# A change to a kernel

A Trainium2 kernel in raw Bass. Each change is traced through the code before it is run; then its result is given, and at the end why.

## The inputs

The reference program's inputs, by name, type and shape:

~~~text
x: float32 [32, 64, 256]
cond_1024: float32 [32, 256]
L0_cond_W_q: float32 [256, 256]
L0_cond_b_q: float32 [256]
L0_cond_W_kv: float32 [256, 512]
L0_cond_b_kv: float32 [512]
L0_cond_no_op_k: float32 [1, 16, 1, 16]
L0_cond_no_op_v: float32 [1, 16, 1, 16]
L0_cond_W_proj: float32 [256, 256]
L0_cond_b_proj: float32 [256]
L0_ffn_router_w: float32 [256, 8]
L0_ffn_router_b: float32 [8]
L0_ffn_w1: float32 [8, 256, 1024]
L0_ffn_b1: float32 [8, 1024]
L0_ffn_w2: float32 [8, 1024, 256]
L0_ffn_b2: float32 [8, 256]
L1_cond_gate_w: float32 [768, 4]
L1_cond_gate_b: float32 [4]
L1_cond_time_w: float32 [256, 8]
L1_cond_time_b: float32 [8]
L1_cond_ew1: float32 [4, 256, 1024]
L1_cond_eb1: float32 [4, 1024]
L1_cond_ew2: float32 [4, 1024, 256]
L1_cond_eb2: float32 [4, 256]
L1_cond_sw1: float32 [256, 1024]
L1_cond_sb1: float32 [1024]
L1_cond_sw2: float32 [1024, 256]
L1_cond_sb2: float32 [256]
L1_ffn_Wr: float32 [256, 8]
L1_ffn_br: float32 [8]
L1_ffn_W1: float32 [8, 256, 1024]
L1_ffn_b1: float32 [8, 1024]
L1_ffn_W2: float32 [8, 1024, 256]
L1_ffn_b2: float32 [8, 256]
L2_cond_Wx: float32 [256, 256]
L2_cond_Wh: float32 [256, 256]
L2_cond_b: float32 [256]
L2_ffn_Wr: float32 [256, 8]
L2_ffn_W1: float32 [8, 256, 1024]
L2_ffn_b1: float32 [8, 1024]
L2_ffn_W2: float32 [8, 1024, 256]
L2_ffn_b2: float32 [8, 256]
L3_cond_w_q: float32 [256, 256]
L3_cond_b_q: float32 [256]
L3_cond_w_k: float32 [256, 256]
L3_cond_b_k: float32 [256]
L3_cond_w_v: float32 [256, 256]
L3_cond_b_v: float32 [256]
L3_cond_w_o: float32 [256, 256]
L3_cond_b_o: float32 [256]
L3_cond_w_f1: float32 [256, 1024]
L3_cond_b_f1: float32 [1024]
L3_cond_w_f2: float32 [1024, 256]
L3_cond_b_f2: float32 [256]
L3_cond_w_ada: float32 [256, 1536]
L3_cond_b_ada: float32 [1536]
L3_ffn_w_gate: float32 [704, 256]
L3_ffn_w_up: float32 [704, 256]
L3_ffn_w_down: float32 [256, 704]
~~~

## The kernel

This version passes the check below. Parts that the changes do not touch are left out, as marked.

~~~python
from contextlib import ExitStack
import numpy as np
import concourse.bass as bass
from concourse import mybir
ALU = mybir.AluOpType
ACT = mybir.ActivationFunctionType
F32 = mybir.dt.float32
BF16 = mybir.dt.bfloat16
I32 = mybir.dt.int32
U32 = mybir.dt.uint32
AX = mybir.AxisListType
P = 128
B = 32
S = 64
D = 256
N = B * S
NT = N // P
KC = D // P
F = 1024
FC = F // P
BLK = 512
NB = N // BLK
TPB = BLK // P
# ... lines 24 to 27 left out
        self.eng, self.sem, self.n = eng, sem, 0
# ... lines 29 to 32 left out
class Sems:
    def __init__(self, nc):
        self.nc, self.stack, self.taken, self.kept = nc, ExitStack(), [], ExitStack()
    def __call__(self, name):
        self.taken.append(self.stack.enter_context(self.nc.semaphore(name)))
        return self.taken[-1]
    def of_pool_dma(self, name):
        return self.kept.enter_context(self.nc.semaphore(name))
# ... lines 41 to 51 left out
        self.stack, self.taken = ExitStack(), []
# ... lines 53 to 59 left out
def setup_phase(nc, sem, st, x, cond):
# ... lines 61 to 63 left out
    with nc.sbuf_tensor("cond_rows", [B, D], F32) as cond_rows, \
            nc.psum_tensor("cond_ps", [P, KC, B], F32) as cond_ps, nc.Block() as block:
# ... lines 66 to 99 left out
def turn_phase(nc, sem, st, tag, src, dst):
    turned, kept = sem(tag + "_turned"), sem(tag + "_kept")
    with nc.psum_tensor(tag + "_ps", [P, 8, 4, P], F32) as ps, nc.Block() as block:
# ... lines 103 to 123 left out
def l0_cond_phase(nc, sem, st, srcT, dstT, W_q, b_q, W_kv, b_kv, no_op_k, no_op_v, W_proj, b_proj):
    with ExitStack() as mem:
# ... lines 126 to 148 left out
        w_in = sem("l0_w_in")
# ... lines 150 to 171 left out
        def _(pe):
# ... lines 173 to 186 left out
            def turn(b):
                for c in range(KC):
                    g = b * KC + c
                    pe.wait_ge(att_done, (b + 1) * TPB)
                    if g >= 2:
                        pe.wait_ge(attT_kept, g - 1)
                    for j in range(TPB):
                        last = pe.transpose(t_ps[:, g % 2, j, :], att[:, b * TPB + j, c * P:(c + 1) * P], st.ident[:, :])
                    last.then_inc(att_turned, 1)
# ... lines 196 to 211 left out
        def _(act):
# ... lines 213 to 231 left out
            for b in range(NB):
                if b + 1 < NB:
                    keep_turned(b + 1)
                for c in range(KC):
                    act.wait_ge(out_made, b * KC + c + 1)
                    act.activation(dstT[:, c, b * BLK:(b + 1) * BLK], o_ps[:, c, :], ACT.Identity,
                                   bias=bp[:, c:c + 1]).then_inc(out_kept, 1)
            act.wait_ge(out_kept, KC * NB)
        @block.vector
        def _(dve):
# ... lines 242 to 263 left out
            for j in range(2):
                dve.tensor_tensor(sc[:, j, :, :], sc[:, j, :, :], top[:, :, :], ALU.subtract).then_inc(shifted, 1)
# ... lines 266 to 288 left out
def split_products(pe, out, lhs, rhs, first, last):
    for i, (a, b) in enumerate(((0, 0), (0, 1), (1, 0))):
        ins = pe.matmul(out, lhs[a], rhs[b], start=(first and i == 0), stop=(last and i == 2))
    return ins
def moe_phase(nc, sem, st, tag, srcT, acc, gates, experts, func):
    E = sum(w1.shape[0] for w1, _, _ in experts)
# ... lines 295 to 297 left out
    CREDIT = 4
    names = "b_in b_turned b_kept b1_set src_hi src_split up_done act_done hi_done h_ready y_done y_free w_in w_hi w_split".split()
    b_in, b_turned, b_kept, b1_set, src_hi, src_split, up_done, act_done, hi_done, h_ready, y_done, y_free, w_in, w_hi, w_split = (
        sem(f"{tag}_{x}") for x in names)
    with ExitStack() as mem:
        sb = lambda name, shape, dt=F32: mem.enter_context(nc.sbuf_tensor(f"{tag}_{name}", shape, dt))
        w1s = [[sb(f"w1_{i}{x}", [P, KC, F], F32R) for x in ("hi", "lo")] for i in range(2)]
        w2s = [[sb(f"w2_{i}{x}", [P, FC, D], F32R) for x in ("hi", "lo")] for i in range(2)]
        xs = [sb(f"x_{x}", [P, KC, N], F32R) for x in ("hi", "lo")]
        hs = [sb(f"h_{x}", [P, FC, BLK], F32R) for x in ("hi", "lo")]
        hf = sb("hf", [P, CREDIT, BLK])
        b1T = sb("b1T", [P, E * FC])
        b1 = [sb(f"b1{i}", [P, FC]) for i in range(2)]
        w1_raw = srcT[:, 0, :].rearrange("p (c f) -> p c f", c=KC)
        w2_raw = srcT[:, 1, :].rearrange("p (c d) -> p c d", c=FC)
        w1_first = hf[:, :, :].rearrange("p a b -> p (a b)").rearrange("p (c f) -> p c f", c=KC)
        first_in = [sem(f"{tag}_first_in{i}") for i in (1, 2)]
        h_ps = mem.enter_context(nc.psum_tensor(tag + "_h_ps", [P, CREDIT, BLK], F32))
        y_ps = mem.enter_context(nc.psum_tensor(tag + "_y_ps", [P, 2, TPB, D], F32))
        block = mem.enter_context(nc.Block())
        def load(sp, W1, W2, e, nth):
            sp.wait_ge(w_split, 2 * nth)
            sp.dma_start(w1_raw, W1[e].rearrange("(c p) f -> p c f", p=P)).then_inc(w_in, 16)
            sp.dma_start(w2_raw, W2[e].rearrange("(c p) d -> p c d", p=P)).then_inc(w_in, 16)
        @block.sync
        def _(sp):
            W1, _, W2 = experts[0]
            sp.dma_start(w1_first, W1[0].rearrange("(c p) f -> p c f", p=P)).then_inc(first_in[0], 16)
            row = 0
            for _, bias, _ in experts:
                n = bias.shape[0] * FC
                sp.dma_start(st.b1rows[row:row + n, :], bias.rearrange("e (c p) -> (e c) p", p=P)).then_inc(b_in, 16)
                row += n
            sp.wait_ge(src_split, 2)
            sp.dma_start(w2_raw, W2[0].rearrange("(c p) d -> p c d", p=P)).then_inc(first_in[1], 16)
# ... lines 333 to 337 left out
        def _(pool):
            pool.wait_ge(src_hi, 2)
            pool.tensor_tensor(xs[1][:, 1, :], srcT[:, 1, :], xs[0][:, 1, :].bitcast(F32), ALU.subtract).then_inc(src_split, 1)
            pool.wait_ge(w_hi, 2)
            pool.tensor_tensor(w2s[0][1][:, :, :], w2_raw, w2s[0][0][:, :, :].bitcast(F32), ALU.subtract).then_inc(w_split, 1)
            def split(e, buf):
                pool.wait_ge(w_hi, 2 * e + 2)
                pool.tensor_tensor(w1s[buf][1][:, :, :], w1_raw, w1s[buf][0][:, :, :].bitcast(F32), ALU.subtract).then_inc(w_split, 1)
                pool.tensor_tensor(w2s[buf][1][:, :, :], w2_raw, w2s[buf][0][:, :, :].bitcast(F32), ALU.subtract).then_inc(w_split, 1)
# ... lines 347 to 351 left out
        def step(pe, n, j, expert):
            buf, blk = (j // NB) % 2, j % NB
            if j % NB == 0:
                pe.wait_ge(w_split, expert * 2 + 1)
            for f in range(FC):
                pe.wait_ge(act_done, n * FC + (f + 1))
                for k in range(KC):
                    last = split_products(pe, h_ps[:, f % CREDIT, :], [w[:, k, f * P:(f + 1) * P] for w in w1s[buf]],
                                          [x[:, k, blk * BLK:(blk + 1) * BLK] for x in xs], k == 0, k == KC - 1)
                last.then_inc(up_done, 1)
            if j % NB == 0:
                pe.wait_ge(w_split, expert * 2 + 2)
            for tt in range(TPB):
                if tt % 2 == 0:
                    pe.wait_ge(y_free, n * TPB + (tt + 2))
                for f in range(FC):
                    if tt == 0:
                        pe.wait_ge(h_ready, n * FC + (f + 1 + CREDIT))
                    last = split_products(pe, y_ps[:, j % 2, tt, :], [h[:, f, tt * P:(tt + 1) * P] for h in hs],
                                          [w[:, f, :] for w in w2s[buf]], f == 0, f == FC - 1)
                if tt % 2 == 1:
                    last.then_inc(y_done, 2)
        @block.tensor
        def _(pe):
            pe.wait_ge(b_in, 16 * len(experts))
            pe.transpose(h_ps[:, CREDIT - 1, 0:E * FC], st.b1rows[0:E * FC, :], st.ident[0:E * FC, 0:E * FC]).then_inc(b_turned, 1)
            pe.wait_ge(b_kept, 1)
# ... lines 379 to 384 left out
        def activate(act, n, j, expert):
            buf = (j // NB) % 2
            if j % NB == 0:
                act.activation(b1[buf][:, :], b1T[:, bass.ds(expert * FC, FC)], ACT.Copy).then_inc(b1_set, 1)
                act.wait_ge(b1_set, expert + 1)
            for f in range(FC):
                act.wait_ge(up_done, n * FC + (f + 1))
                act.wait_ge(h_ready, n * FC + (f + 1))
                act.activation(hf[:, f % CREDIT, :], h_ps[:, f % CREDIT, :], func, bias=b1[buf][:, f:f + 1]).then_inc(act_done, 1)
        @block.scalar
        def _(act):
            act.wait_ge(b_turned, 1)
            act.activation(b1T[:, :], h_ps[:, CREDIT - 1, 0:E * FC], ACT.Copy).then_inc(b_kept, 1)
            act.activation(xs[0][:, 0, :], srcT[:, 0, :], ACT.Copy).then_inc(src_hi, 1)
            act.wait_ge(b_kept, 1)
            act.sem_inc(act_done, CREDIT)
# ... lines 401 to 406 left out
        def _(dve):
            dve.tensor_copy(xs[0][:, 1, :], srcT[:, 1, :]).then_inc(src_hi, 1)
            dve.sem_inc(y_free, 2 * TPB)
            dve.sem_inc(h_ready, CREDIT)
            dve.wait_ge(src_hi, 2)
            dve.tensor_tensor(xs[1][:, 0, :], srcT[:, 0, :], xs[0][:, 0, :].bitcast(F32), ALU.subtract).then_inc(src_split, 1)
            dve.wait_ge(first_in[0], 16)
            dve.tensor_copy(w1s[0][0][:, :, :], w1_first).then_inc(w_hi, 1)
            dve.wait_ge(w_hi, 1)
            dve.tensor_tensor(w1s[0][1][:, :, :], w1_first, w1s[0][0][:, :, :].bitcast(F32), ALU.subtract).then_inc(w_split, 1)
            dve.wait_ge(first_in[1], 16)
            dve.tensor_copy(w2s[0][0][:, :, :], w2_raw).then_inc(w_hi, 1)
            def weights_hi(e, buf):
                dve.wait_ge(w_in, e * 32)
                dve.tensor_copy(w1s[buf][0][:, :, :], w1_raw).then_inc(w_hi, 1)
                dve.tensor_copy(w2s[buf][0][:, :, :], w2_raw).then_inc(w_hi, 1)
            def split(n):
                for f in range(FC):
                    dve.wait_ge(act_done, n * FC + (f + 1 + CREDIT))
                    dve.tensor_copy(hs[0][:, f, :], hf[:, f % CREDIT, :]).then_inc(hi_done, 1)
                    dve.wait_ge(hi_done, n * FC + (f + 1))
                    dve.tensor_tensor(hs[1][:, f, :], hf[:, f % CREDIT, :], hs[0][:, f, :].bitcast(F32),
                                      ALU.subtract).then_inc(h_ready, 1)
            def add(n, j, expert):
                for tt in range(TPB):
                    t = (j % NB) * TPB + tt
                    dve.wait_ge(y_done, n * TPB + (tt - tt % 2 + 2))
                    dve.scalar_tensor_tensor(out=acc[:, t, :], in0=y_ps[:, j % 2, tt, :],
                                             scalar=gates[:, t, bass.ds(expert, 1)], in1=acc[:, t, :],
                                             op0=ALU.mult, op1=ALU.add).then_inc(y_free, 1)
            with dve.Fori(0, looped) as p:
                for j in range(2 * NB):
                    n = p * (2 * NB) + j
                    split(n)
                    if j == 1:
                        weights_hi(2 * p + 1, 1)
                    if j == NB + 1:
                        weights_hi(2 * p + 2, 0)
                    add(n, j, p * 2 + j // NB)
            for j in range(rest * NB):
                n = looped * 2 * NB + j
                split(n)
                if j == 1 and rest == 2:
                    weights_hi(E - 1, 1)
                add(n, j, looped * 2 + j // NB)
            dve.wait_ge(y_free, (E * NB + 2) * TPB)
ROW = D + 8
PADS = BLK
def dispatch_phase(nc, sem, st, tag, srcT, rows, sums):
    NS = PADS // P
    with ExitStack() as mem:
# ... lines 458 to 472 left out
        names = "c0 c1 chain turned kept gates_in mask_in pos_made key_made hot_made hot_used rows_made stored".split()
# ... lines 474 to 493 left out
        def _(sp):
            sp.dma_start(sums[0:N, :].rearrange("(t p) d -> p t d", p=P), st.res[:, :, :]).then_inc(stored, 16)
            sp.wait_ge(c1, 6)
            sp.dma_start(sums[N:N + PADS, :].rearrange("(t p) d -> p t d", p=P), zero[:, :, 0:D]).then_inc(stored, 16)
            sp.dma_start(rows[N:N + PADS, :].rearrange("(t p) d -> p t d", p=P), zero[:, :, :]).then_inc(stored, 16)
            sp.wait_ge(kept, NT // 2)
            sp.wait_ge(gates_in, 1)
            sp.dma_start(rows[0:N, :].rearrange("(t p) d -> p t d", p=P), tok[:, :, :]).then_inc(stored, 16)
            sp.wait_ge(stored, 64)
        @block.tensor
        def _(pe):
# ... lines 505 to 515 left out
            for e in range(E8):
                for t in range(NT):
                    n = e * NT + t
                    pe.wait_ge(hot_made, n + 1)
                    pe.matmul(row_ps[:, e * NS * 3:(e + 1) * NS * 3], hot[:, n % HOTS, :],
                              grouped[:, e, t, :, :].rearrange("p j k -> p (j k)"), start=(n == 0), stop=(t == NT - 1),
                              skip_group_check=True).then_inc(hot_used, 1)
# ... lines 523 to 531 left out
        def _(dve):
# ... lines 533 to 536 left out
            dve.tensor_tensor(prior[:, :, :], running[:, :, :], st.mask[:, :, :], ALU.subtract).then_inc(mask_in, 1)
# ... lines 538 to 547 left out
            for j in range(NS):
                for k in range(3):
                    last = dve.tensor_tensor(grouped[:, :, :, j, k], in_group[:, j, :, :], bc(numberf[:, :, k], 1, E8), ALU.mult)
            link(last)
            for n in range(E8 * NT):
                if n >= HOTS:
                    dve.wait_ge(hot_used, n - HOTS + 1)
                dve.tensor_scalar(hot[:, n % HOTS, :], places[:, :], place[:, n // NT, n % NT:n % NT + 1], None,
                                  ALU.is_equal).then_inc(hot_made, 1)
            dve.wait_ge(rows_made, 1)
            got = row_ps[:, 0:E8 * NS * 3].rearrange("p (e j k) -> p e j k", e=E8, k=3)
            link(dve.tensor_scalar(row[:, :, :], got[:, :, :, 1], float(P), None, ALU.mult))
            link(dve.tensor_tensor(row[:, :, :], row[:, :, :], got[:, :, :, 0], ALU.add))
# ... lines 561 to 572 stand in the diff
    HB = 4
    with ExitStack() as mem:
        sb = lambda name, shape, dt=F32: mem.enter_context(nc.sbuf_tensor(f"{tag}_{name}", shape, dt))
        w1s = [[sb(f"w1_{i}{x}", [P, KC, F], F32R) for x in ("hi", "lo")] for i in range(2)]
        w2s = [[sb(f"w2_{i}{x}", [P, FC, D], F32R) for x in ("hi", "lo")] for i in range(2)]
        xs = [sb(f"x_{x}", [P, KC, slots], F32R) for x in ("hi", "lo")]
        hs = [sb(f"h_{x}", [P, FC, slots], F32R) for x in ("hi", "lo")]
        hf = sb("hf", [P, HB, slots])
# ... lines 581 to 599 stand in the diff
        @block.gpsimd
        def _(pool):
            def gather(e):
                for j, (_, r) in enumerate(tiles):
                    if e >= 3:
                        pool.wait_ge(scaled, (e - 3) * J + j + 1)
# ... lines 606 to 629 stand in the diff
        def _(pe):
            pe.wait_ge(b_in, 16)
            pe.transpose(h_ps[:, 0, 0:E8 * FC], st.b1rows[:, :], st.ident[0:E8 * FC, 0:E8 * FC]).then_inc(b_turned, 1)
            pe.wait_ge(b_kept, 1)
            def turn(e):
                if e >= 1:
                    pe.wait_ge(x_ready, e)
                for j, (a, r) in enumerate(tiles):
                    pe.wait_ge(gathered[(e % 3) * J + j], 16 * (e // 3 + 1))
# ... lines 639 to 648 stand in the diff
                        pe.wait_ge(act_done, n - HB + 1)
                    for k in range(KC):
# ... lines 651 to 669 stand in the diff
            act.activation(b1T[:, :], h_ps[:, 0, 0:E8 * FC], ACT.Copy).then_inc(b_kept, 1)
            act.wait_ge(b_kept, 1)
            def rows_hi(e):
                act.wait_ge(x_turned, e + 1)
                act.activation(xs[0][:, :, :], x_ps[:, :, 0:slots], ACT.Copy).then_inc(x_hi, 1)
            rows_hi(0)
            for e in range(E8):
# ... lines 677 to 682 stand in the diff
                                   bias=b1T[:, n:n + 1]).then_inc(act_done, 1)
                if e + 1 < E8:
# ... lines 685 to 716 stand in the diff
        self.res = sb("res", [P, NT, D])
        self.cT = sb("cT", [P, KC, N])
        self.cT2 = sb("cT2", [P, KC, N])
        self.ident = sb("ident", [P, P])
        self.ones = sb("ones", [P, P])
        self.tri = sb("tri", [P, P])
        self.sel = sb("sel", [B, N])
        self.condT = sb("condT", [P, KC, B])
        self.b1rows = sb("b1rows", [FC * 8, P])
        self.gates = sb("gates", [P, NT, 8])
        self.mask = sb("mask", [P, 8, NT])
        self.slot_row = stack.enter_context(nc.sbuf_tensor("slot_row", [P, 8, 4], U32))
        self.ada = sb("ada", [B, 6 * D])
        self.res_loaded = sem("res_loaded")
E8 = 8
CAPACITY = -(-N * 5 // (E8 * 4))
CHOSEN = N * 2 // E8
class Router:
    def __init__(self, nc, sem, mem, tag, biased):
# ... lines 736 to 738 left out
        self.bias = sb("bias", [P, E8])
# ... lines 740 to 743 left out
        self.w_in, self.logits_made = sem(tag + "_w_in"), sem(tag + "_logits_made")
# ... lines 745 to 747 left out
    def load(self, sp, W, b):
        sp.dma_start(self.w[:, :, :], W.rearrange("(c p) e -> p c e", p=P)).then_inc(self.w_in, 16)
        if b is not None:
            sp.dma_start(self.bias[:, :], b.partition_broadcast(P)).then_inc(self.w_in, 16)
# ... lines 752 to 758 left out
    def logits(self, dve, link):
# ... lines 760 to 764 left out
        link(dve.tensor_tensor(self.g[:, :, :], made, bc(self.bias[:, :], 1, NT), ALU.add))
        return self.g[:, :, :]
    def softmax(self, dve, link):
# ... lines 768 to 770 left out
        dve.tensor_tensor(g, logits, bc(row, 2, E8), ALU.subtract).then_inc(self.shifted, 1)
# ... lines 772 to 779 left out
    def prefix_inputs(self, dve, link, mask, notfirst, running, prior):
        flat = lambda ap: ap.rearrange("p e t -> p (e t)")
        link(dve.tensor_tensor_scan(flat(running), flat(notfirst), flat(mask), 0.0, ALU.mult, ALU.add))
        dve.tensor_tensor(prior, running, mask, ALU.subtract).then_inc(self.mask_made, 1)
# ... lines 784 to 792 left out
def l0_router_phase(nc, sem, st, srcT, W, b):
    with ExitStack() as mem:
# ... lines 795 to 798 left out
        before = sb("before", [P, E8, E8])
# ... lines 800 to 822 left out
        def _(dve):
# ... lines 824 to 835 left out
            link(dve.tensor_scalar(running[:, :, :], r.pos(), float(CAPACITY) + 0.5, None, ALU.is_lt))
            link(dve.tensor_tensor(st.mask[:, :, :], mask[:, :, :], running[:, :, :], ALU.mult))
            link(dve.tensor_tensor(st.gates[:, :, :], r.g[:, :, :], by_tile(st.mask[:, :, :]), ALU.mult))
def l1_router_phase(nc, sem, st, srcT, W, b):
    STEPS, THRESH = 25, 1e-9
    MIDS = 3
    with ExitStack() as mem:
# ... lines 843 to 858 left out
        def _(dve):
# ... lines 860 to 864 left out
            link(dve.tensor_tensor(width[:, :], width[:, :], lo[:, :], ALU.subtract))
            for m in range(MIDS):
                dve.tensor_scalar(quarters[:, m, :], width[:, :], 0.25 * (m + 1), None, ALU.mult)
            link(dve.tensor_tensor(diff[:, :, :], xs[:, :, :], bc(lo[:, :], 2, E8), ALU.subtract))
# ... lines 869 to 874 left out
            with dve.Fori(0, STEPS // 2) as i:
# ... lines 876 to 881 left out
                then(dve.tensor_tensor(diffs[:, :, :, :], bc(xs[:, :, :], 1, MIDS), bc(mid[:, :, :], 3, E8), ALU.subtract))
# ... lines 883 to 896 left out
            link(dve.tensor_tensor(diff[:, :, :], xs[:, :, :], bc(lower, 2, E8), ALU.subtract))
# ... lines 898 to 979 left out
def bias2_phase(nc, sem, st, tag, gates, E, acc, b2s, fresh=False):
    in_, turned, kept = sem(tag + "_in"), sem(tag + "_turned"), sem(tag + "_kept")
    made, added = sem(tag + "_made"), sem(tag + "_added")
    with nc.sbuf_tensor(tag + "_b2", [E, D], F32) as b2, \
            nc.sbuf_tensor(tag + "_gT", [E, N], F32) as gT, \
            nc.psum_tensor(tag + "_g_ps", [P, NB, BLK], F32) as g_ps, \
            nc.psum_tensor(tag + "_y_ps", [P, 4, 512], F32) as y_ps, nc.Block() as block:
# ... lines 987 to 993 left out
        def _(pe):
# ... lines 995 to 998 left out
            for t in range(NT):
# ... lines 1000 to 1002 left out
                pe.matmul(y_ps[:, t % 4, 0:D], gT[:, t * P:(t + 1) * P], b2[:, :], start=True, stop=True).then_inc(made, 1)
# ... lines 1004 to 1009 left out
        def _(dve):
            for t in range(NT):
                dve.wait_ge(made, t + 1)
                if fresh:
                    dve.tensor_copy(acc[:, t, :], y_ps[:, t % 4, 0:D]).then_inc(added, 1)
# ... lines 1015 to 1028 left out
        above, equal, before = sb("above", [B, E4, E4]), sb("equal", [B, E4, E4]), sb("before", [B, E4, E4])
# ... lines 1030 to 1032 left out
        w_in, cst, silu_done = sem("g1_w_in"), sem("g1_const"), sem("g1_silu_done")
# ... lines 1034 to 1121 left out
HID = 704
# ... lines 1123 to 1137 left out
class Quant:
# ... lines 1139 to 1141 left out
        self.scale, self.inv = sb("scale", [P, self.nb]), sb("inv", [P, self.nb])
        self.a, self.low, self.high = (sb(x, [P, self.nb, QB]) for x in ("a", "low", "high"))
    def __call__(self, dve, link, x, out):
        scale, a, low = self.scale[:, :], self.a[:, :, :], self.low[:, :, :]
# ... lines 1146 to 1152 left out
class QuantWeights:
# ... lines 1154 to 1158 left out
        self.w_in, self.rounded, self.stored, self.chain = (sem(f"qw_{x}") for x in ("w_in", "rounded", "stored", "chain"))
    def load(self, sp):
        w_gate, w_up, w_down = self.w
        split, off = HID // P, HID % P
        gu, w_in = self.gu, self.w_in
# ... lines 1164 to 1181 left out
def l2_cond_phase(nc, sem, st, srcT, dstT, Wx, Wh, b, later_weights):
    with ExitStack() as mem:
        rounding = QuantWeights(nc, sem, mem, *later_weights)
        sb = lambda name, shape, dt=F32: mem.enter_context(nc.sbuf_tensor("n2_" + name, shape, dt))
        wx, wh, bias = sb("wx", [P, KC, D]), sb("wh", [P, KC, D]), sb("bias", [P, KC])
        GS = BLK // B
        GROUPS = S // GS
        sums = [[mem.enter_context(nc.psum_tensor(f"n2_sums{i}{c}", [P, BLK], F32)) for c in range(KC)] for i in range(2)]
        w_in = sem("n2_w_in")
# ... lines 1191 to 1239 left out
        def _(act):
            act.wait_ge(w_in, 48)
            for s in range(S):
                for c in range(KC):
                    act.wait_ge(made[c], s + 1)
                    act.activation(dst[:, c, :, s], sums[s // GS % 2][c][:, s % GS * B:(s % GS + 1) * B], ACT.Tanh,
                                   bias=bias[:, c:c + 1]).then_inc(kept[c], 1)
# ... lines 1247 to 1253 left out
def clip_factor(dve, link, sqrt_sem, nth, n2, n, f, scale=1.0):
# ... lines 1255 to 1265 left out
        w_in, made, kept, raised = sem("ada_w_in"), sem("ada_made"), sem("ada_kept"), sem("ada_raised")
# ... lines 1267 to 1372 left out
def l3_linear_phase(nc, sem, st, tag, src, fac, ws, bs, dst, n2, width):
    K = src.shape[2] // P
    M = dst.shape[2]
    cut = [(a, min(a + 512, M)) for a in range(0, M, 512)]
    nparts = M // width
    with ExitStack() as mem:
        sb = lambda name, shape: mem.enter_context(nc.sbuf_tensor(f"{tag}_{name}", shape, F32))
        w, bias, srcT, sq = sb("w", [P, K, M]), sb("bias", [P, M]), sb("srcT", [P, 2, K, P]), sb("sq", [P, 2, M])
        t_ps = mem.enter_context(nc.psum_tensor(tag + "_t_ps", [P, 2, max(K, 4), P], F32))
        o_ps = mem.enter_context(nc.psum_tensor(tag + "_o_ps", [P, 2, len(cut), 512], F32))
        w_in, turned, kept, made = (sem(f"{tag}_{x}") for x in ("w_in", "turned", "kept", "made"))
# ... lines 1384 to 1394 left out
        def _(pe):
            def turn(t):
                if t >= 2:
                    pe.wait_ge(kept, t - 1)
                for k in range(K):
                    last = pe.transpose(t_ps[:, t % 2, k, :], src[:, t, k * P:(k + 1) * P], st.ident[:, :])
                last.then_inc(turned, 1)
# ... lines 1402 to 1481 left out
def l3_attn_phase(nc, sem, st, tag, qkv, out, fac):
    Q2 = 2 * P
    with ExitStack() as mem:
# ... lines 1485 to 1504 left out
        def _(pe):
            def turn(t):
                if t >= 2:
                    pe.wait_ge(k_kept, t - 1)
                    pe.wait_ge(q_kept, KC * (t - 1))
                for i in range(2 * KC):
                    last = pe.transpose(t_ps[:, t % 2, i, :], qkv[:, t, i * P:(i + 1) * P], st.ident[:, :])
                last.then_inc(turned, 1)
            def score(t):
# ... lines 1514 to 1517 left out
                for a in range(2):
                    for c in range(KC):
                        for g in range(4):
                            rows = slice(32 * g, 32 * g + 32)
# ... lines 1522 to 1525 left out
            def weigh(t):
# ... lines 1527 to 1530 left out
                for h in range(H):
                    c, g, j = h // 8, (h % 8) // 2, h % 2
                    for a in range(2):
                        rows = slice(a * S, (a + 1) * S)
# ... lines 1535 to 1580 left out
        def _(dve):
# ... lines 1582 to 1607 left out
            def sums(t):
# ... lines 1609 to 1633 left out
def l3_mobius_phase(nc, sem, st, tag, u, n2u, gate, x, n2x, dst):
    with ExitStack() as mem:
# ... lines 1636 to 1640 left out
        chain, root, spread, z_done, sq_done, thin, tanhed, dots, scaled, final, mid = (
# ... lines 1642 to 1663 left out
        def _(dve):
# ... lines 1665 to 1705 left out
            def scale(t):
                if t >= 4:
                    dve.wait_ge(final, t - 3)
                dve.tensor_scalar(prod[:, t % 4, :], x[:, t, :], a1[:, t:t + 1], None, ALU.mult).then_inc(scaled, 1)
            scale(0)
            for t in range(NT):
                if t + 1 < NT:
                    scale(t + 1)
                dve.wait_ge(scaled, t + 1)
# ... lines 1715 to 1717 left out
def l3_cond(nc, sem, st, x, dst, w):
    l3_ada_phase(nc, sem, st, w["w_ada"], w["b_ada"])
    with ExitStack() as mem:
# ... lines 1721 to 1732 left out
        with nc.sbuf_tensor("l3_hid", [P, NT, F], F32) as hid, nc.sbuf_tensor("l3_nu", [P, NT, 1], F32) as nu2:
# ... lines 1734 to 1747 left out
def l3_ffn_phases(nc, sem, st, src, res, out, kept_gu, kept_dn):
# ... lines 1749 to 1751 left out
    with ExitStack() as keep:
# ... lines 1753 to 1793 left out
        XT, HT = 4, 2
        LAG = 2 * HT
        with ExitStack() as mem:
# ... lines 1797 to 1800 left out
            silu, up, hid = sb("silu", [P, 2, HID]), sb("up", [P, 2, HID]), sb("hid", [P, 2, HT, HID])
# ... lines 1802 to 1805 left out
            half = HID // 2
            g_ps = mem.enter_context(nc.psum_tensor("f_g_ps", [P, 4, 512], F32))
            x_ps = mem.enter_context(nc.psum_tensor("f_x_ps", [P, 4, P], F32))
            h_ps = mem.enter_context(nc.psum_tensor("f_h_ps", [P, 2, 4, P], F32))
            y_ps = mem.enter_context(nc.psum_tensor("f_y_ps", [P, 512], F32))
            names = ("x_abs x_coded x_quanted x_turned x_kept gu_made silu_kept up_kept hid_made h_abs h_coded h_quanted "
                     "h_turned h_kept y_made y_kept y_done chain").split()
            (x_abs, x_coded, x_quanted, x_turned, x_kept, gu_made, silu_kept, up_kept, hid_made, h_abs, h_coded, h_quanted,
             h_turned, h_kept, y_made, y_kept, y_done, chain) = (sem("f_" + x) for x in names)
# ... lines 1815 to 1818 left out
            def _(sp):
                for t in range(NT):
                    sp.wait_ge(y_done, t + 1)
# ... lines 1822 to 1825 left out
            def _(pe):
                def turn_in(t):
# ... lines 1828 to 1832 left out
                    last.then_inc(x_turned, 1)
                def gate_up(t):
# ... lines 1835 to 1838 left out
                    for i in range(4):
                        for k in range(KC):
                            last = pe.matmul(g_ps[:, i, 0:half], xT[:, t % 2, k, :], guT[:, k, i * half:(i + 1) * half],
                                             start=(k == 0), stop=(k == KC - 1))
                    last.then_inc(gu_made, 1)
                def turn_hidden(t):
# ... lines 1845 to 1847 left out
                    for j in range(HC):
                        last = pe.transpose(h_ps[0:rows_of(j), j // 4, j % 4, :], hq[:, t // HT % 2, t % HT, j * P:j * P + rows_of(j)],
                                            st.ident[:, :])
                    last.then_inc(h_turned, 1)
                def down(t):
                    pe.wait_ge(h_kept, t + 1)
                    if t >= 1:
                        pe.wait_ge(y_kept, t)
                    for j in range(HC):
                        r = rows_of(j)
                        last = pe.matmul(y_ps[:, 0:D], hT[0:r, t % 2, j, :], dT[0:r, j, :], start=(j == 0), stop=(j == HC - 1))
                    last.then_inc(y_made, 1)
                turn_in(0)
                for i in range(NT + LAG):
# ... lines 1862 to 1867 left out
                    if i >= LAG:
                        down(i - LAG)
            @block.scalar
            def _(act):
# ... lines 1872 to 1875 left out
                def keep_in(t):
                    act.wait_ge(x_turned, t + 1)
# ... lines 1878 to 1880 left out
                def keep_gate_up(t):
# ... lines 1882 to 1884 left out
                    act.activation(silu[:, t % 2, :].rearrange("p (a b) -> p a b", a=2), g_ps[:, 0:2, 0:half],
                                   ACT.Silu).then_inc(silu_kept, 1)
                    act.activation(up[:, t % 2, :].rearrange("p (a b) -> p a b", a=2), g_ps[:, 2:4, 0:half],
# ... lines 1888 to 1893 left out
                def keep_hidden(t):
# ... lines 1895 to 1897 left out
                    act.activation(hT[:, t % 2, 0:4, :], h_ps[:, 0, :, :], ACT.Copy)
                    act.activation(hT[:, t % 2, 4, :], h_ps[:, 1, 0, :], ACT.Copy)
                    act.activation(hT[0:last_rows, t % 2, 5, :], h_ps[0:last_rows, 1, 1, :], ACT.Copy).then_inc(h_kept, 1)
                def keep_out(t):
# ... lines 1902 to 1904 left out
                    act.activation(y[:, t % 4, :], y_ps[:, 0:D], ACT.Copy).then_inc(y_kept, 1)
# ... lines 1906 to 1948 left out
            def _(pool):
                def scale_in(b):
                    pool.wait_ge(x_coded, b + 1)
                    if b >= 2:
                        pool.wait_ge(x_turned, XT * (b - 1))
                    pool.tensor_tensor(xq[:, b % 2, :, :].rearrange("p t (n q) -> p (t n) q", q=QB), in_blocks(x_codes[:, :]),
                                       bc(x_scale[:, b % 2, :], 2, QB), ALU.mult).then_inc(x_quanted, 1)
                def multiply(t):
# ... lines 1957 to 1960 left out
                    pool.tensor_tensor(hid[:, t // HT % 2, t % HT, :], silu[:, t % 2, :], up[:, t % 2, :],
# ... lines 1962 to 1968 left out
                def add(t):
                    pool.wait_ge(y_kept, t + 1)
                    pool.tensor_tensor(y[:, t % 4, :], y[:, t % 4, :], res[:, t, :], ALU.add).then_inc(y_done, 1)
# ... lines 1972 to 1982 left out
def adaln_ffn_4_layers(nc, a, out):
    with ExitStack() as stack:
        sem = Sems(nc)
        st = State(nc, stack, sem)
        w = lambda prefix, *names: [a[prefix + n] for n in names]
        spare = st.cT2[:, :, :].rearrange("p c (t d) -> p (c t) d", d=D)
        rows = nc.dram_tensor("token_rows", (N + PADS, ROW), F32).ap()
        sums = nc.dram_tensor("token_sums", (N + PADS, D), F32).ap()
        kept_gu = nc.dram_tensor("rounded_gate_up", (P, GT * D), F32).ap()
        kept_dn = nc.dram_tensor("rounded_down", (P, KC * HID), F32).ap()
        setup_phase(nc, sem, st, a["x"], a["cond_1024"])
        turn_phase(nc, sem, st, "t0", st.res, st.cT)
        l0_cond_phase(nc, sem, st, st.cT, st.cT2, *w("L0_cond_", "W_q", "b_q", "W_kv", "b_kv", "no_op_k", "no_op_v", "W_proj", "b_proj"))
# ... lines 1996 to 2002 stand in the diff
        bias2_phase(nc, sem, st, "b21", st.gates, E4 + 1, spare,
                    [a["L1_cond_eb2"], a["L1_cond_sb2"].unsqueeze(0)], fresh=True)
        moe_phase(nc, sem, st, "e1", st.cT, spare, st.gates,
                  [w("L1_cond_", "ew1", "eb1", "ew2"), [x.unsqueeze(0) for x in w("L1_cond_", "sw1", "sb1", "sw2")]],
                  ACT.Gelu_apprx_tanh)
        turn_phase(nc, sem, st, "t2", spare, st.cT)
        l1_router_phase(nc, sem, st, st.cT, *w("L1_ffn_", "Wr", "br"))
        bias2_phase(nc, sem, st, "b22", st.gates, E8, st.res, w("L1_ffn_", "b2"))
        moe_phase(nc, sem, st, "e2", st.cT, st.res, st.gates, [w("L1_ffn_", "W1", "b1", "W2")], ACT.Relu)
        sem.layer_end()
        turn_phase(nc, sem, st, "t3", st.res, st.cT)
        l2_cond_phase(nc, sem, st, st.cT, st.cT2, *w("L2_cond_", "Wx", "Wh", "b"),
                      [*w("L3_ffn_", "w_gate", "w_up", "w_down"), kept_gu, kept_dn])
# ... lines 2016 to 2022 stand in the diff
        sem.layer_end()
        l3_ffn_phases(nc, sem, st, spare, st.res, out, kept_gu, kept_dn)
        sem.stack.close()
        sem.kept.close()
def kernel(**inputs):
    import numpy as _np
    import concourse.bacc as _bacc
    from concourse import mybir as _mybir
    from concourse.bass_utils import run_bass_kernel_spmd as _run
    nc = _bacc.Bacc("TRN2", target_bir_lowering=False, num_devices=1)
    arrays, args = {}, {}
    for name, value in inputs.items():
# ... lines 2035 to 2041 left out
~~~

## The check

Each version is built for the chip and then run in the instruction-level simulator with its race detector on. The run must end, and the outputs must be finite and agree with the reference within bounds. A version can fail by a data race, a semaphore race, a deadlock, NaN or inf, wrong values, a read of memory that it has not written, or a refusal by the build. The simulator fills memory that was never written with NaN and refuses most reads of bytes that still belong to an earlier tile. The race detector takes semaphore waits and drains, with what follows from them, as order. Queue order serves between TensorE's matmuls and transposes, except in the row-tile case below; on another engine it does not order a compute instruction's write after an earlier compute instruction's read, whatever the distance. It also counts as data races, when nothing orders them, two engines on one PSUM bank and 32-partition quadrant, reads included; two matmuls from different row tiles of one tiling mode into one bank and quadrant; and two Pool instructions in which different Q7 cores both read or both write the same 16 partitions, the cores being counted from each operand's start partition. A wait on an engine's compute instruction covers its earlier compute instructions. Most reads of SBUF or PSUM bytes last written under another tensor's name are refused, padding included.

## Change 1, to the kernel above

~~~diff
--- before.py
+++ after.py
@@ -561,12 +561,12 @@
             link(dve.tensor_scalar(miss[:, :, :], got[:, :, :, 2], -1.0, 1.0, ALU.mult, ALU.add))
             link(dve.tensor_tensor(miss[:, :, :], miss[:, :, :], bc(pad[:, :], 1, E8), ALU.mult))
             link(dve.tensor_tensor(st.slot_row[:, :, :], row[:, :, :], miss[:, :, :], ALU.add))
-def routed_moe_phase(nc, sem, st, tag, rows, sums, slots, W1, b1, W2, func, spare):
+def routed_moe_phase(nc, sem, st, tag, rows, sums, slots, W1, b1, W2, func, spares):
     tiles = [(a, min(P, slots - a)) for a in range(0, slots, P)]
     J = len(tiles)
-    names = ("b_in b_turned b_kept w_in w_hi w_split x_turned x_hi x_ready up_done act_done hi_done h_ready "
+    names = ("b_in b_turned b_kept w1_in w2_in w1_hi w2_hi w1_split w2_split x_turned x_hi x_ready up_done act_done h_ready "
              "y_done scaled res_in").split()
-    b_in, b_turned, b_kept, w_in, w_hi, w_split, x_turned, x_hi, x_ready, up_done, act_done, hi_done, h_ready, \
+    b_in, b_turned, b_kept, w1_in, w2_in, w1_hi, w2_hi, w1_split, w2_split, x_turned, x_hi, x_ready, up_done, act_done, h_ready, \
         y_done, scaled, res_in = (sem(f"{tag}_{x}") for x in names)
     y_out = sem.of_pool_dma(tag + "_y_out")
     gathered = [sem.of_pool_dma(f"{tag}_gathered{i}") for i in range(3 * J)]
@@ -581,19 +581,23 @@
         taken = sb("taken", [P, 3, J, ROW])
         y = sb("y", [P, 2, J, D])
         b1T = sb("b1T", [P, E8 * FC])
-        w1_raw = spare[:, 0, :].rearrange("p (c f) -> p c f", c=KC)
-        w2_raw = spare[:, 1, :].rearrange("p (c d) -> p c d", c=FC)
+        w1_raw = [s[:, 0, :].rearrange("p (c f) -> p c f", c=KC) for s in spares]
+        w2_raw = [s[:, 1, :].rearrange("p (c d) -> p c d", c=FC) for s in spares]
         h_ps = mem.enter_context(nc.psum_tensor(tag + "_h_ps", [P, HB, 512], F32))
         y_ps = mem.enter_context(nc.psum_tensor(tag + "_y_ps", [P, 2, 2, D], F32))
         x_ps = mem.enter_context(nc.psum_tensor(tag + "_x_ps", [P, KC, 512], F32))
         block = mem.enter_context(nc.Block())
         @block.sync
         def _(sp):
-            sp.dma_start(st.b1rows[:, :], b1.rearrange("e (c p) -> (e c) p", p=P)).then_inc(b_in, 16)
             for e in range(E8):
-                sp.wait_ge(w_split, 2 * e)
-                sp.dma_start(w1_raw, W1[e].rearrange("(c p) f -> p c f", p=P)).then_inc(w_in, 16)
-                sp.dma_start(w2_raw, W2[e].rearrange("(c p) d -> p c d", p=P)).then_inc(w_in, 16)
+                if e >= 2:
+                    sp.wait_ge(w1_split, 2 * (e - 1))
+                sp.dma_start(w1_raw[e % 2], W1[e].rearrange("(c p) f -> p c f", p=P)).then_inc(w1_in, 16)
+                if e == 0:
+                    sp.dma_start(st.b1rows[:, :], b1.rearrange("e (c p) -> (e c) p", p=P)).then_inc(b_in, 16)
+                if e >= 2:
+                    sp.wait_ge(w2_split, 2 * (e - 1))
+                sp.dma_start(w2_raw[e % 2], W2[e].rearrange("(c p) d -> p c d", p=P)).then_inc(w2_in, 16)
             sp.wait_ge(y_out, 16 * E8 * J)
             sp.dma_start(st.res[:, :, :], sums[0:N, :].rearrange("(t p) d -> p t d", p=P)).then_inc(res_in, 16)
             sp.wait_ge(res_in, 16)
@@ -606,24 +610,15 @@
                     pool.indirect_dma_start(out=taken[0:r, e % 3, j, :], out_offset=None, in_=rows,
                                             in_offset=bass.IndirectOffsetOnAxis(ap=st.slot_row[0:r, e, j:j + 1], axis=0)
                                             ).then_inc(gathered[(e % 3) * J + j], 16)
-            def split(e):
-                pool.wait_ge(w_hi, 2 * e + 1)
-                pool.tensor_tensor(w1s[e % 2][1][:, :, :], w1_raw, w1s[e % 2][0][:, :, :].bitcast(F32), ALU.subtract).then_inc(w_split, 1)
-                pool.wait_ge(w_hi, 2 * e + 2)
-                pool.tensor_tensor(w2s[e % 2][1][:, :, :], w2_raw, w2s[e % 2][0][:, :, :].bitcast(F32), ALU.subtract).then_inc(w_split, 1)
             gather(0)
             gather(1)
-            split(0)
             for e in range(E8):
-                if e + 1 < E8:
-                    split(e + 1)
                 if e + 2 < E8:
                     gather(e + 2)
+                if e >= 1:
+                    pool.wait_ge(y_out, 16 * e * J)
                 for j, (_, r) in enumerate(tiles):
-                    n = e * J + j
-                    pool.wait_ge(scaled, n + 1)
-                    if n >= 1:
-                        pool.wait_ge(y_out, 16 * n)
+                    pool.wait_ge(scaled, e * J + j + 1)
                     pool.indirect_dma_start(out=sums, out_offset=bass.IndirectOffsetOnAxis(ap=st.slot_row[0:r, e, j:j + 1], axis=0),
                                             in_=y[0:r, e % 2, j, :], in_offset=None, compute_op=ALU.add).then_inc(y_out, 16)
         @block.tensor
@@ -639,10 +634,9 @@
                     for k in range(KC):
                         last = pe.transpose(x_ps[:, k, a:a + r], taken[0:r, e % 3, j, k * P:(k + 1) * P], st.ident[0:r, 0:r])
                 last.then_inc(x_turned, 1)
-            turn(0)
-            for e in range(E8):
+            def up(e):
                 pe.wait_ge(x_ready, e + 1)
-                pe.wait_ge(w_split, 2 * e + 1)
+                pe.wait_ge(w1_split, 2 * (e + 1))
                 for f in range(FC):
                     n = e * FC + f
                     if n >= HB:
@@ -651,19 +645,24 @@
                         last = split_products(pe, h_ps[:, f % HB, 0:slots], [w[:, k, f * P:(f + 1) * P] for w in w1s[e % 2]],
                                               [x[:, k, :] for x in xs], k == 0, k == KC - 1)
                     last.then_inc(up_done, 1)
+            def down(e):
+                pe.wait_ge(w2_split, 2 * (e + 1))
+                if e >= 1:
+                    pe.wait_ge(scaled, e * J)
+                for f in range(FC):
+                    pe.wait_ge(h_ready, e * FC + f + 1)
+                    for j, (a, r) in enumerate(tiles):
+                        for i, (h, w) in enumerate(((0, 0), (0, 1), (1, 0))):
+                            last = pe.matmul(y_ps[0:r, j // 2, j % 2, :], hs[h][:, f, a:a + r], w2s[e % 2][w][:, f, :],
+                                             start=(f == 0 and i == 0 and j % 2 == 0), stop=(f == FC - 1 and i == 2),
+                                             skip_group_check=True)
+                last.then_inc(y_done, 1)
+            turn(0)
+            for e in range(E8):
+                up(e)
                 if e + 1 < E8:
                     turn(e + 1)
-                pe.wait_ge(w_split, 2 * e + 2)
-                for j, (a, r) in enumerate(tiles):
-                    if e >= 1 and j % 2 == 0:
-                        pe.wait_ge(scaled, (e - 1) * J + min(j + 2, J))
-                    for f in range(FC):
-                        if j == 0:
-                            pe.wait_ge(h_ready, e * FC + f + 1)
-                        last = split_products(pe, y_ps[0:r, j // 2, j % 2, :], [h[:, f, a:a + r] for h in hs],
-                                              [w[:, f, :] for w in w2s[e % 2]], f == 0, f == FC - 1)
-                    if j % 2 == 1 or j == J - 1:
-                        last.then_inc(y_done, 1)
+                down(e)
         @block.scalar
         def _(act):
             act.wait_ge(b_turned, 1)
@@ -677,6 +676,7 @@
                 for f in range(FC):
                     n = e * FC + f
                     act.wait_ge(up_done, n + 1)
+                    act.activation(hs[0][:, f, :], h_ps[:, f % HB, 0:slots], func, bias=b1T[:, n:n + 1])
                     if n >= HB:
                         act.wait_ge(h_ready, n - HB + 1)
                     act.activation(hf[:, f % HB, :], h_ps[:, f % HB, 0:slots], func,
@@ -685,32 +685,59 @@
                     rows_hi(e + 1)
         @block.vector
         def _(dve):
-            def weights_hi(e):
-                dve.wait_ge(w_in, 32 * (e + 1))
-                dve.tensor_copy(w1s[e % 2][0][:, :, :], w1_raw).then_inc(w_hi, 1)
-                dve.tensor_copy(w2s[e % 2][0][:, :, :], w2_raw).then_inc(w_hi, 1)
+            def w1_high(e):
+                dve.wait_ge(w1_in, 16 * (e + 1))
+                dve.tensor_copy(w1s[e % 2][0][:, :, :], w1_raw[e % 2]).then_inc(w1_hi, 1)
+            def w1_low(e, c):
+                dve.wait_ge(w1_hi, e + 1)
+                dve.tensor_tensor(w1s[e % 2][1][:, c, :], w1_raw[e % 2][:, c, :], w1s[e % 2][0][:, c, :].bitcast(F32),
+                                  ALU.subtract).then_inc(w1_split, 1)
+            def w2_high(e):
+                dve.wait_ge(w2_in, 16 * (e + 1))
+                dve.tensor_copy(w2s[e % 2][0][:, :, :], w2_raw[e % 2]).then_inc(w2_hi, 1)
+            def w2_low(e, c):
+                half = slice(c * FC // 2, (c + 1) * FC // 2)
+                dve.wait_ge(w2_hi, e + 1)
+                dve.tensor_tensor(w2s[e % 2][1][:, half, :], w2_raw[e % 2][:, half, :], w2s[e % 2][0][:, half, :].bitcast(F32),
+                                  ALU.subtract).then_inc(w2_split, 1)
             def rows_lo(e):
                 dve.wait_ge(x_hi, e + 1)
                 dve.tensor_tensor(xs[1][:, :, :], x_ps[:, :, 0:slots], xs[0][:, :, :].bitcast(F32), ALU.subtract).then_inc(x_ready, 1)
-            weights_hi(0)
+            def scale(e):
+                dve.wait_ge(y_done, e + 1)
+                for j, (_, r) in enumerate(tiles):
+                    if e >= 2:
+                        dve.wait_ge(y_out, 16 * (e - 1) * J)
+                    dve.tensor_scalar(y[0:r, e % 2, j, :], y_ps[0:r, j // 2, j % 2, :], taken[0:r, e % 3, j, D + e:D + e + 1],
+                                      None, ALU.mult).then_inc(scaled, 1)
+            w1_high(0)
+            w1_low(0, 0)
+            w1_low(0, 1)
             rows_lo(0)
+            w2_high(0)
+            w2_low(0, 0)
+            w2_low(0, 1)
             for e in range(E8):
+                more = e + 1 < E8
                 for f in range(FC):
                     n = e * FC + f
                     dve.wait_ge(act_done, n + 1)
-                    dve.tensor_copy(hs[0][:, f, :], hf[:, f % HB, :]).then_inc(hi_done, 1)
-                    dve.wait_ge(hi_done, n + 1)
                     dve.tensor_tensor(hs[1][:, f, :], hf[:, f % HB, :], hs[0][:, f, :].bitcast(F32), ALU.subtract).then_inc(h_ready, 1)
-                    if f == FC - 2 and e + 1 < E8:
-                        weights_hi(e + 1)
-                if e + 1 < E8:
+                    if f == 0 and e >= 1:
+                        scale(e - 1)
+                    if f == 2 and more:
+                        w1_high(e + 1)
+                    if f == 3 and more:
+                        w1_low(e + 1, 0)
+                    if f == 4 and more:
+                        w1_low(e + 1, 1)
+                    if f == 6 and more:
+                        w2_high(e + 1)
+                if more:
                     rows_lo(e + 1)
-                for j, (_, r) in enumerate(tiles):
-                    dve.wait_ge(y_done, e * -(-J // 2) + j // 2 + 1)
-                    if e >= 2:
-                        dve.wait_ge(y_out, 16 * ((e - 2) * J + j + 1))
-                    dve.tensor_scalar(y[0:r, e % 2, j, :], y_ps[0:r, j // 2, j % 2, :], taken[0:r, e % 3, j, D + e:D + e + 1],
-                                      None, ALU.mult).then_inc(scaled, 1)
+                    w2_low(e + 1, 0)
+                    w2_low(e + 1, 1)
+            scale(E8 - 1)
 class State:
     def __init__(self, nc, stack, sem):
         sb = lambda name, shape: stack.enter_context(nc.sbuf_tensor(name, shape, F32))
@@ -1996,7 +2023,7 @@
         l0_router_phase(nc, sem, st, st.cT2, *w("L0_ffn_", "router_w", "router_b"))
         bias2_phase(nc, sem, st, "b20", st.gates, E8, st.res, w("L0_ffn_", "b2"))
         dispatch_phase(nc, sem, st, "d0", st.cT2, rows, sums)
-        routed_moe_phase(nc, sem, st, "e0", rows, sums, CAPACITY, *w("L0_ffn_", "w1", "b1", "w2"), ACT.Gelu, st.cT)
+        routed_moe_phase(nc, sem, st, "e0", rows, sums, CAPACITY, *w("L0_ffn_", "w1", "b1", "w2"), ACT.Gelu, [st.cT, st.cT2])
         sem.layer_end()
         turn_phase(nc, sem, st, "t1", st.res, st.cT)
         l1_gates_phase(nc, sem, st, st.cT, *w("L1_cond_", "gate_w", "gate_b", "time_w", "time_b"))
@@ -2016,7 +2043,7 @@
         l2_router_phase(nc, sem, st, st.cT2, *w("L2_ffn_", "Wr"))
         bias2_phase(nc, sem, st, "b23", st.gates, E8, st.res, w("L2_ffn_", "b2"))
         dispatch_phase(nc, sem, st, "d2", st.cT2, rows, sums)
-        routed_moe_phase(nc, sem, st, "e3", rows, sums, CHOSEN, *w("L2_ffn_", "W1", "b1", "W2"), ACT.Gelu, st.cT)
+        routed_moe_phase(nc, sem, st, "e3", rows, sums, CHOSEN, *w("L2_ffn_", "W1", "b1", "W2"), ACT.Gelu, [st.cT, st.cT2])
         sem.layer_end()
         names = "w_q b_q w_k b_k w_v b_v w_o b_o w_f1 b_f1 w_f2 b_f2 w_ada b_ada".split()
         l3_cond(nc, sem, st, st.res, spare, dict(zip(names, w("L3_cond_", *names))))
~~~

### Trace

1. The diff, in order.
- Signature: `spare` becomes the list `spares`. `w_in`, `w_hi` and `w_split` each split into a w1 and a w2 semaphore, and `hi_done` goes.
- Raw staging: `w1_raw` and `w2_raw` become two-entry lists over `st.cT` and `st.cT2`.
- SP: two experts of raw weights may load ahead, counted by `w1_in` and `w2_in`; the `b1rows` load moves after the first w1 load.
- Pool: `split` is removed, and scatter-adds wait on `y_out` once per expert rather than once per tile.
- PE: `up` and `down` are split. `down` loops f outside j, with `start` only on even j, and increments `y_done` once per expert.
- ACT: a new activation writes `hs[0]` straight from `h_ps`.
- DVE: takes over the low halves, and `scale(e-1)` moves to f == 0 of expert e.
- Callers pass `[st.cT, st.cT2]`.

2. Staging shapes. `cT2` is [P, 2, 2048]. KC*F = 2*1024 = 2048 and FC*D = 8*256 = 2048, so both rearranges fit. Does anything need `cT2` afterwards? Dispatch took it as source in an earlier phase. Afterwards `turn_phase` t1 writes `cT`, and `spare` (over `cT2`) is a destination: `fresh=True` in b21, and `dst` in `l3_cond`. DVE reads the raw bytes under the names `cT` and `cT2`, after DMAs to those same names. No fault there.

3. SP's first trips. For e=0: `sp.dma_start(w1_raw[e % 2], ...).then_inc(w1_in, 16)`, then b1rows, then w2. For e=1, `if e >= 2:` is false, so there is no wait: W1[1] goes to `cT2`, again `.then_inc(w1_in, 16)`. DMAs 0 and 1 are both in flight on `w1_in`. The consumer is `dve.wait_ge(w1_in, 16 * (e + 1))`, which for e=0 is `w1_in >= 16`. Can increments of DMA 1 help meet it? SP does not wait for DMA 0 or for `w1_high(0)` before issuing DMA 1, so nothing excludes it. The Trainium skill's DMA page says that completion is not FIFO per issuing engine, that each participating SDMA engine posts its own +1, and that two DMAs in flight on one semaphore let a wait for the first pass before its data has landed; it asks for one semaphore per in-flight slot. So 16 may be, for example, 12 of DMA 0 plus 4 of DMA 1.

4. The same question for w2 and a middle trip. `w2_in` has the same form: e=0 and e=1 are both issued before `w2_high(0)` waits for 16. At e=2 SP waits `w1_split >= 2`, which proves that expert 0 was read but says nothing about DMA 1. DMA 2 can then be in flight with DMA 1 while DVE waits `w1_in >= 32`. At e=7 the wait is `w1_split >= 12`, covering experts 0 to 5, so DMAs 6 and 7 overlap in the same way. In the old code, `sp.wait_ge(w_split, 2 * e)` let only one expert's pair be in flight, and DVE waited for the whole 32. That closing wait is gone. `gathered` uses 3*J separate semaphores; `w1_in` has no such separation.

5. Raw and weight buffer reuse, apart from landing. DMA e into raw[e % 2] follows `w1_split >= 2*(e-1)`, which is both low halves of experts 0..e-2; the high copy is earlier on DVE. `w1s[(e+1)%2]` is overwritten at f == 2 of e, after `act_done` of e, hence after `up_done` of `up(e)`, which follows `up(e-1)` on PE. `w2s` at f == 6 follows `down(e-1)` likewise. Both close.

6. ACT's new `hs[0]` write. It waits only `up_done` n+1. For e=1, f=0 that is `up(1)`, after `down(0)` in PE order, and MATMULs complete in program order, so PE's reads of `hs[0]` are over. DVE's reads for e=0 ended too, since `down(0)` waited for `h_ready` up to 8. DVE's subtract waits `act_done` n+1, from the later ACT instruction, which covers the un-incremented one. PE reaches `hs[0]` through `h_ready`. The F32R output from ACT matches the existing `xs[0]` write.

7. `down` accumulation. One `y_ps` pair is 2*256*4 = 2048 bytes, one bank. With slots 320 the tiles are 128, 128, 64 and J=3; with 512, J=4. The start at j=0 clears the whole bank on all four quadrants, so j=1's first product overwrites, and later ones add. For j=2 with 64 rows, the start clears the two quadrants used; at J=4 both j=2 and j=3 have 128 rows. `skip_group_check=True` is present. Values come out right.

8. Counts and cycles. `y_done` is 1 per expert against `scale`'s e+1. `down(1)` waits `scaled >= J`, made by `scale(0)` at f == 0 of e=1; that needs `act_done` 9, from `up(1)`, which precedes `down(1)`. `up(1)` needs `w1_split` 4, made at f=3 and f=4 of e=0, and `x_ready` 2. Gather(e+2) waits for `scaled` of e-1, made before `down(e)`. The last `scale(7)` needs `y_out` 16*6*J, already issued by Pool. No cycle.

9. Scatter-adds. Up to J accumulating DMAs of one expert now overlap on `sums`; across experts `pool.wait_ge(y_out, 16 * e * J)` waits for the complete total, so that count is unambiguous. Do tiles share rows? The lines making `place` and `pad` are only partly printed. Tokens should be distinct within one expert, but a detector taking the whole `sums` operand could object. This stays possible, not shown.

10. Weighing. The riskiest place is `w1_in`: its first wait of 16 can be met by increments of two unordered DMAs, on every schedule where SP runs ahead, and SP has no wait there. It stands at the start of the phase, before any scatter. The wrong early read of `w1_raw[0]` would be its data-race consequence, but the fault is in the semaphore. The overlapping scatters rank second. The forecast is a semaphore race; a pass remains possible if same-queue DMAs are taken as completing in order.

Verdict before the run: it fails with a semaphore race (chance of passing: 17 in 100).

### Result

The version failed with a semaphore race.

~~~text
SemaphoreRace: DVE (I-3323) waits for semaphore $158 e0_w1_in >= 16, which can be met by SP (I-1624) (incremented it to 16) and also by SP (I-1627) (incremented it to 32): on hardware the wait may pass after either.
~~~

## Trying a fix

Steps 3 and 4 found it: `e0_w1_in` is the semaphore, SP's I-1624 and I-1627 are the w1 loads of experts 0 and 1, and DVE's I-3323 is the wait in `w1_high(0)`. `w2_in` has the same slip. Each staging slot needs its own semaphore.

~~~diff
--- before.py
+++ after.py
@@ -565,7 +565,8 @@
     tiles = [(a, min(P, slots - a)) for a in range(0, slots, P)]
     J = len(tiles)
-    names = ("b_in b_turned b_kept w1_in w2_in w1_hi w2_hi w1_split w2_split x_turned x_hi x_ready up_done act_done h_ready "
+    w1_in, w2_in = ([sem(f"{tag}_{x}_in{i}") for i in range(2)] for x in ("w1", "w2"))
+    names = ("b_in b_turned b_kept w1_hi w2_hi w1_split w2_split x_turned x_hi x_ready up_done act_done h_ready "
              "y_done scaled res_in").split()
-    b_in, b_turned, b_kept, w1_in, w2_in, w1_hi, w2_hi, w1_split, w2_split, x_turned, x_hi, x_ready, up_done, act_done, h_ready, \
+    b_in, b_turned, b_kept, w1_hi, w2_hi, w1_split, w2_split, x_turned, x_hi, x_ready, up_done, act_done, h_ready, \
         y_done, scaled, res_in = (sem(f"{tag}_{x}") for x in names)
     y_out = sem.of_pool_dma(tag + "_y_out")
@@ -593,10 +594,10 @@
                 if e >= 2:
                     sp.wait_ge(w1_split, 2 * (e - 1))
-                sp.dma_start(w1_raw[e % 2], W1[e].rearrange("(c p) f -> p c f", p=P)).then_inc(w1_in, 16)
+                sp.dma_start(w1_raw[e % 2], W1[e].rearrange("(c p) f -> p c f", p=P)).then_inc(w1_in[e % 2], 16)
                 if e == 0:
                     sp.dma_start(st.b1rows[:, :], b1.rearrange("e (c p) -> (e c) p", p=P)).then_inc(b_in, 16)
                 if e >= 2:
                     sp.wait_ge(w2_split, 2 * (e - 1))
-                sp.dma_start(w2_raw[e % 2], W2[e].rearrange("(c p) d -> p c d", p=P)).then_inc(w2_in, 16)
+                sp.dma_start(w2_raw[e % 2], W2[e].rearrange("(c p) d -> p c d", p=P)).then_inc(w2_in[e % 2], 16)
             sp.wait_ge(y_out, 16 * E8 * J)
             sp.dma_start(st.res[:, :, :], sums[0:N, :].rearrange("(t p) d -> p t d", p=P)).then_inc(res_in, 16)
@@ -687,5 +688,5 @@
         def _(dve):
             def w1_high(e):
-                dve.wait_ge(w1_in, 16 * (e + 1))
+                dve.wait_ge(w1_in[e % 2], 16 * (e // 2 + 1))
                 dve.tensor_copy(w1s[e % 2][0][:, :, :], w1_raw[e % 2]).then_inc(w1_hi, 1)
             def w1_low(e, c):
@@ -694,5 +695,5 @@
                                   ALU.subtract).then_inc(w1_split, 1)
             def w2_high(e):
-                dve.wait_ge(w2_in, 16 * (e + 1))
+                dve.wait_ge(w2_in[e % 2], 16 * (e // 2 + 1))
                 dve.tensor_copy(w2s[e % 2][0][:, :, :], w2_raw[e % 2]).then_inc(w2_hi, 1)
             def w2_low(e, c):
~~~

Loads e and e + 2 now share a semaphore, and SP issues the later one only after `w1_split` or `w2_split` shows that DVE waited for and read the earlier. The waits rise 16, 32, 48, 64 per slot. Two more semaphores per routed phase should fit, though left-out lines take others. The main remaining risk is the J scatter-adds of one expert in flight on `sums`, which the first fault may have hidden. A pass is more likely than not. Chance of passing: 70 in 100.

The patched version passed the check.

The pass confirms that one semaphore per staging slot ends the race and that no second fault showed behind it; the patched version was not run on a chip. The patch cures the fault: no wait is added and two experts' loads still overlap, at the price of two more semaphores per routed phase. No run tested the `w2_in` part alone. The overlapping scatter-adds, the forecast's main doubt, passed too.

## Why change 1 failed

The rule: a wait must be reachable only by the increments it stands for, or by later ones ordered after the wait or after those increments. The Trainium skill's DMA page gives the chip's reason, and reports stale data where two DMAs in flight shared one semaphore. Before the change, `sp.wait_ge(w_split, 2 * e)` held each expert's loads back, and DVE waited for the full `32 * (e + 1)`.

The trace in hindsight. Step 3 decided it, with the exact wait and both loads; step 4 extends it rightly to `w2_in` and the later experts. Step 9 rested on partly printed slot lines and left overlapping scatter-adds open. The patched version keeps them, up to J at a time, so the checker accepts them here. Step 10's doubt about same-queue completion order is settled against it by the message.

To carry over. When a change lets a second DMA be issued before the first one's wait has passed, check whether the second one's increments can help to meet that wait. If they can, give each buffer in flight its own semaphore, order the second DMA after the first one's increments, or let the wait count both in full. The waits on `y_out` count all J scatter-adds of an expert in full, so those may share one semaphore.
